# A change to a kernel

A Trainium2 kernel in raw Bass. Each change is traced through the code before it is run; then its result is given, and at the end why.

## The inputs

From the reference program:

~~~python
kernel_name = 'mk_seq_postln_d1_jaxref_r8_d0f9a2'
_drawn_inputs = setup_inputs
def setup_inputs(seed: int=0):
    np.random.seed(seed)
    _w = jnp.asarray
    def _L0_attn_setup():
        import jax, jax.numpy as jnp
        import numpy as np
        B, K, D = (8, 256, 128)
        INNER = 2 * D
        EPS = 1e-05
        def _silu(x):
            return x * jax.nn.sigmoid(x)
        key = jax.random.key(seed)
        k0, k1, k2, k3 = jax.random.split(key, 4)
        s_in = 1.0 / np.sqrt(D)
        s_inner = 1.0 / np.sqrt(INNER)
        return {'x': jax.random.normal(k0, (B, K, D), dtype=jnp.float32), 'w_norm': jnp.ones((D,), dtype=jnp.float32), 'W_in': (jax.random.normal(k1, (2 * INNER, D)) * s_in).astype(jnp.float32), 'W_dt': (jax.random.normal(k2, (INNER, INNER)) * s_inner).astype(jnp.float32), 'b_dt': jnp.zeros((INNER,), dtype=jnp.float32), 'W_out': (jax.random.normal(k3, (D, INNER)) * s_inner).astype(jnp.float32)}
    _L0_attn_in = _L0_attn_setup()
    def _L0_ffn_setup():
        import jax, jax.numpy as jnp
        import numpy as np
        def _binarize(w):
            alpha = jax.lax.stop_gradient(jnp.mean(jnp.abs(w), axis=1, keepdims=True))
            bw = alpha * jnp.sign(w)
            return w + jax.lax.stop_gradient(bw - w)
        key = jax.random.key(seed)
        k1, k2, k3, k4, k5 = jax.random.split(key, 5)
        D, H = (128, 512)
        x = jax.random.normal(k1, (64, 196, D), dtype=jnp.float32)
        w1 = jax.random.normal(k2, (H, D), dtype=jnp.float32) * 0.02
        b1 = jax.random.normal(k3, (H,), dtype=jnp.float32) * 0.02
        w2 = jax.random.normal(k4, (D, H), dtype=jnp.float32) * 0.02
        b2 = jax.random.normal(k5, (D,), dtype=jnp.float32) * 0.02
        return {'x': x, 'w1': w1, 'b1': b1, 'w2': w2, 'b2': b2}
    _L0_ffn_in = _L0_ffn_setup()
    _d = {'L0_attn_x': _L0_attn_in['x'], 'L0_attn_w_norm': _L0_attn_in['w_norm'], 'L0_attn_W_in': _L0_attn_in['W_in'], 'L0_attn_W_dt': _L0_attn_in['W_dt'], 'L0_attn_b_dt': _L0_attn_in['b_dt'], 'L0_attn_W_out': _L0_attn_in['W_out'], 'L0_ffn_w1': _L0_ffn_in['w1'], 'L0_ffn_b1': _L0_ffn_in['b1'], 'L0_ffn_w2': _L0_ffn_in['w2'], 'L0_ffn_b2': _L0_ffn_in['b2']}
    _x0 = _d['L0_attn_x']
    _d['L0_attn_x'] = jax.random.normal(jax.random.fold_in(jax.random.key(seed), 1), (8, 256, 128), dtype=_x0.dtype)
    del _x0
    return _d
def setup_inputs(seed=0):
    import zlib
    import numpy as np
    out = dict(_drawn_inputs(seed))
    spreads = {'L0_attn_w_norm': (1.0, 0.2), 'L0_attn_b_dt': (0.0, 0.8)}
    factors = {'L0_ffn_b1': 8.0, 'L0_ffn_b2': 2.785}
    for name, (base, spread) in spreads.items():
        noise = np.random.default_rng([zlib.crc32(name.encode()), seed]).standard_normal(out[name].shape)
        drawn = base * np.exp(spread * noise) if base else spread * noise
        out[name] = jnp.asarray(drawn.astype(out[name].dtype))
    for name, factor in factors.items():
        out[name] = (out[name] * factor).astype(out[name].dtype)
    return out
~~~

## The kernel

This version passes the check below.

~~~python
from contextlib import ExitStack
import concourse.bass as bass
from concourse import mybir
ALU = mybir.AluOpType
ACT = mybir.ActivationFunctionType
AX_X = mybir.AxisListType.X
F32 = mybir.dt.float32
F32R = mybir.dt.float32r
P = 128
RMS_EPS = 1e-5
LN_EPS = 1e-5
def gated_scan_then_binary_ffn(nc, x, w_norm, W_inT, W_dtT, b_dt, W_outT, w1, w1T, b1, w2, w2T, b2, out):
    TOK, D = x.shape
    INNER = W_dtT.shape[0]
    H = w1T.shape[1]
    SEQ = 256
    GT = 512
    G = TOK // GT
    J = GT // P
    B = GT // SEQ
    C = INNER // P
    HC = H // P
    assert D == P and GT % SEQ == 0 and TOK % GT == 0
    steps = [("u", 0, 0), ("u", 0, 1), ("z", 0, 0), ("z", 0, 1), ("l", 0, 1), ("l", 0, 0), ("u", 1, 0), ("u", 1, 1),
             ("z", 1, 1), ("l", 1, 1), ("u", 2, 1), ("l", 1, 0), ("u", 3, 1), ("u", 2, 0), ("z", 3, 0), ("l", 2, 1),
             ("z", 1, 0), ("l", 2, 0), ("z", 2, 1), ("z", 2, 0), ("u", 3, 0), ("z", 3, 1), ("l", 3, 0), ("h", 0, 3),
             ("h", 0, 2), ("h", 0, 1), ("h", 0, 0), ("l", 3, 1), ("h", 1, 2), ("h", 1, 1), ("h", 1, 3), ("h", 1, 0),
             ("h", 2, 2), ("h", 2, 3), ("h", 2, 0), ("h", 2, 1), ("h", 3, 2), ("h", 3, 3), ("h", 3, 0), ("h", 3, 1)]
    nth = {step: i for i, step in enumerate(steps)}
    assert len(nth) == G * (3 * C + HC)
    BANKS = 4
    PIECES = [[(0, 4)], [(0, 4)], [(0, 2), (2, 4)], [(0, 2), (2, 3), (3, 4)]]
    STORES = [(0, [0]), (2, [0]), (1, [0]), (2, [1]), (3, [0]), (3, [2]), (3, [1])]
    rows_order = [("s", 0, 0), ("a", 0, 0), ("s", 1, 0), ("s", 2, 0), ("y", 0, 0), ("s", 3, 0), ("y", 1, 0), ("y", 2,
                  0), ("y", 2, 1), ("y", 3, 0), ("y", 3, 2), ("y", 3, 1)]
    assert len(rows_order) == G + 1 + sum(len(p) for p in PIECES)
    ROW_BANKS = 2
    turns_order = [("x", 0, 0), ("x", 0, 1), ("x", 1, 0), ("x", 2, 0), ("x", 3, 0), ("x1", 0, 0), ("x1", 1, 0),
                   ("x1", 2, 0), ("x1", 3, 0)]
    assert len(turns_order) == 2 * G + 1
    TURN_BANKS = 2
    JH = J // 2
    HALF = JH * P
    squares_by_scalar = [3]
    squares_by_vector = [0, 1, 2]
    split_gate = {2}
    WARM = 10
    def unit(kind, g, piece=0):
        return rows_order.index((kind, g, piece))
    def tiles_before(g, i):
        leaving = [(of, piece) for kind, of, piece in rows_order if kind == "y"]
        return sum(PIECES[of][piece][1] - PIECES[of][piece][0] for of, piece in leaving[:leaving.index((g, i))])
    def turned(kind, g, half=0):
        return turns_order.index((kind, g, half))
    def read_last(kinds, g):
        return max(i for (kind, of, c), i in nth.items() if kind in kinds and of == g) + 1
    with ExitStack() as ctx:
        def sb(name, shape, dt=F32):
            return ctx.enter_context(nc.sbuf_tensor(name, shape, dt))
        def ps(name, shape):
            return ctx.enter_context(nc.psum_tensor(name, shape, F32))
        def sem(name):
            return ctx.enter_context(nc.semaphore(name))
        def by_group(name):
            return [sem(f"{name}{g}") for g in range(G)]
        def by_chunk(name):
            return [[sem(f"{name}{g}_{c}") for c in range(C)] for g in range(G)]
        def by_piece(name):
            return [[sem(f"{name}{g}_{i}") for i in range(len(PIECES[g]))] for g in range(G)]
        wnorm_sb = sb("wnorm_sb", [P, 1])
        win_sb = sb("win_sb", [P, 2 * INNER])
        win_hi = sb("win_hi", [P, 2 * INNER], F32R)
        win_lo = sb("win_lo", [P, 2 * INNER], F32R)
        wdt_sb = sb("wdt_sb", [P, C, INNER])
        wout_sb = sb("wout_sb", [P, C, D])
        bdt_sb = sb("bdt_sb", [P, C])
        half_bdt = sb("half_bdt", [P, C])
        wdt_hi = sb("wdt_hi", [P, C, INNER], F32R)
        wdt_lo = sb("wdt_lo", [P, C, INNER], F32R)
        w1T_sb = sb("w1T_sb", [P, H])
        sign1 = sb("sign1", [P, H], F32R)
        w1_sb = sb("w1_sb", [P, HC, D])
        sum1 = sb("sum1", [P, HC])
        alpha1 = sb("alpha1", [P, HC])
        b1_sb = sb("b1_sb", [P, HC])
        w2T_sb = sb("w2T_sb", [P, HC, D])
        sign2 = sb("sign2", [P, HC, D])
        w2_sb = sb("w2_sb", [P, H])
        sum2 = sb("sum2", [P, 1])
        diag2 = sb("diag2", [P, D])
        bw2T = sb("bw2T", [P, HC, D])
        b2_sb = sb("b2_sb", [P, D])
        ident = sb("ident", [P, P])
        ones = sb("ones", [P, P])
        minus_half = sb("minus_half", [P, J])
        x_sb = sb("x_sb", [P, G, J, D])
        square = sb("square", [P, 2, D])
        square_s = sb("square_s", [P, 2, D])
        sumsq = sb("sumsq", [P, G, J])
        meansq = sb("meansq", [P, G, J])
        rms_inv = sb("rms_inv", [P, G, J])
        xs = sb("xs", [P, 2, J, D])
        hT_hi = sb("hT_hi", [P, G, GT], F32R)
        hT_lo = sb("hT_lo", [P, G, GT], F32R)
        u = sb("u", [P, G, C, GT])
        z = sb("z", [P, G, C, GT])
        u_hi = sb("u_hi", [P, 2, C, GT], F32R)
        u_lo = sb("u_lo", [P, 2, C, GT], F32R)
        t = sb("t", [P, 2, C, GT])
        lam = sb("lam", [P, 2, C, GT])
        s = sb("s", [P, 2, C, GT])
        gated = z
        v1 = sb("v1", [P, G, J, D])
        stats1 = sb("stats1", [P, G, J, 6])
        stats2 = sb("stats2", [P, G, J, 6])
        mv1 = sb("mv1", [P, G, J, 2])
        vare1 = sb("vare1", [P, G, J])
        rstd1 = sb("rstd1", [P, G, J])
        shift1 = sb("shift1", [P, G, J])
        x1 = sb("x1", [P, G, J, D])
        x1T_hi = sb("x1T_hi", [P, 2, GT], F32R)
        x1T_lo = sb("x1T_lo", [P, 2, GT], F32R)
        hid = sb("hid", [P, 2, HC, GT])
        v2 = sb("v2", [P, G, J, D])
        mv2 = sb("mv2", [P, G, J, 2])
        vare2 = sb("vare2", [P, G, J])
        rstd2 = sb("rstd2", [P, G, J])
        shift2 = sb("shift2", [P, G, J])
        y = v2
        turn = [ps(f"turn{i}", [P, GT]) for i in range(TURN_BANKS)]
        rows = [ps(f"rows{i}", [P, J, D]) for i in range(ROW_BANKS)]
        wide = [ps(f"wide{i}", [P, GT]) for i in range(BANKS)]
        x_in = by_group("x_in")
        x_rest_in = sem("x_rest_in")
        win_in = [sem(f"win_in_{kind}") for kind in "uz"]
        winhi_ready = [sem(f"winhi_ready_{kind}") for kind in "uz"]
        winlo_ready = [sem(f"winlo_ready_{kind}") for kind in "uz"]
        wnorm_in, wdt_in, wout_in, bdt_in = (sem(n) for n in ("wnorm_in", "wdt_in", "wout_in", "bdt_in"))
        w1_in, w1T_in, b1_in, w2_in, w2T_in, b2_in = (
            sem(n) for n in ("w1_in", "w1T_in", "b1_in", "w2_in", "w2T_in", "b2_in"))
        zeroed = sem("zeroed")
        ident_ready = sem("ident_ready")
        power_ready = sem("power_ready")
        ones_ready = sem("ones_ready")
        meansq_ready = sem("meansq_ready")
        averaged = sem("averaged")
        sumsq_ready = sem("sumsq_ready")
        rms_ready = by_group("rms_ready")
        xs_ready = by_group("xs_ready")
        turn_ready = sem("turn_ready")
        turn_taken = sem("turn_taken")
        hThi_ready = by_group("hThi_ready")
        chunk_ready = sem("chunk_ready")
        chunk_taken = sem("chunk_taken")
        half_bdt_ready = sem("half_bdt_ready")
        lam_ready = by_chunk("lam_ready")
        wdthi_ready = sem("wdthi_ready")
        wdtlo_ready = sem("wdtlo_ready")
        uhi_ready = {g: [sem(f"uhi_ready{g}_{c}") for c in range(C)] for g in split_gate}
        ulo_ready = {g: [sem(f"ulo_ready{g}_{c}") for c in range(C)] for g in split_gate}
        drive_ready = by_chunk("drive_ready")
        scan_done = by_chunk("scan_done")
        gated_ready = by_group("gated_ready")
        rows_ready = sem("rows_ready")
        rows_taken = sem("rows_taken")
        stats1_done = sem("stats1_done")
        stats2_done = sem("stats2_done")
        var1_ready = sem("var1_ready")
        var2_ready = sem("var2_ready")
        vare1_ready = sem("vare1_ready")
        vare2_ready = by_piece("vare2_ready")
        rstd1_ready = sem("rstd1_ready")
        rstd2_ready = by_piece("rstd2_ready")
        shift1_ready = by_group("shift1_ready")
        shift2_ready = by_piece("shift2_ready")
        x1_ready = by_group("x1_ready")
        x1b_ready = by_group("x1b_ready")
        x1hi_ready = sem("x1hi_ready")
        sign1_ready = sem("sign1_ready")
        sign2_ready = sem("sign2_ready")
        sum1_ready = sem("sum1_ready")
        sum2_ready = sem("sum2_ready")
        diag2_ready = sem("diag2_ready")
        alpha1_ready = sem("alpha1_ready")
        y_ready = by_piece("y_ready")
        stored = sem("stored")
        block = ctx.enter_context(nc.Block())
        x_dram = x.rearrange("(g j p) d -> g p j d", p=P, j=J)
        out_dram = out.rearrange("(g j p) d -> g p j d", p=P, j=J)
        def of_half(columns, half):
            return columns[:, half * HALF:(half + 1) * HALF]
        def of_kind(weights, i):
            return weights[:, i * INNER:(i + 1) * INNER]
        def offset(dst, mean, rstd):
            return nc.vector.scalar_tensor_tensor(out=dst, in0=mean, scalar=-1.0, in1=rstd, op0=ALU.mult, op1=ALU.mult)
        @block.sync
        def _(sp):
            def load_x(g):
                sp.dma_start(x_sb[:, g], x_dram[g]).then_inc(x_in[g], 16)
            sp.dma_start(x_sb[:, 0, 0:JH], x_dram[0][:, 0:JH]).then_inc(x_in[0], 16)
            sp.dma_start(win_sb[:, 0:INNER], W_inT[:, 0:INNER]).then_inc(win_in[0], 16)
            sp.dma_start(x_sb[:, 0, JH:J], x_dram[0][:, JH:J]).then_inc(x_rest_in, 16)
            sp.dma_start(win_sb[:, INNER:2 * INNER], W_inT[:, INNER:2 * INNER]).then_inc(win_in[1], 16)
            load_x(1)
            sp.dma_start(wdt_sb[:], W_dtT.rearrange("(c p) n -> p c n", p=P)).then_inc(wdt_in, 16)
            load_x(2)
            load_x(3)
            sp.dma_start(wout_sb[:], W_outT.rearrange("(c p) n -> p c n", p=P)).then_inc(wout_in, 16)
            sp.dma_start(w1T_sb[:], w1T).then_inc(w1T_in, 16)
            sp.dma_start(w2T_sb[:], w2T.rearrange("(c p) d -> p c d", p=P)).then_inc(w2T_in, 16)
            sp.dma_start(w2_sb[:], w2).then_inc(w2_in, 16)
            sp.dma_start(w1_sb[:], w1.rearrange("(c p) d -> p c d", p=P)).then_inc(w1_in, 16)
            sp.dma_start(b1_sb[:], b1).then_inc(b1_in, 16)
            sp.dma_start(b2_sb[:], b2.to_broadcast([P, D])).then_inc(b2_in, 16)
            for g, pieces in STORES:
                for i in pieces:
                    sp.wait_ge(y_ready[g][i], 1)
                a, b = PIECES[g][pieces[0]][0], PIECES[g][pieces[-1]][1]
                sp.dma_start(out_dram[g][:, a:b], y[:, g, a:b]).then_inc(stored, 16)
            sp.wait_ge(stored, 16 * len(STORES))
        @block.gpsimd
        def _(pool):
            nc.gpsimd.memset(ones[:], 1.0).then_inc(ones_ready, 1)
            nc.gpsimd.memset(ident[:], 0.0).then_inc(zeroed, 1)
            nc.gpsimd.memset(minus_half[:], -0.5).then_inc(power_ready, 1)
            pool.wait_ge(zeroed, 1)
            nc.gpsimd.affine_select(out=ident[:], in_=ident[:], compare_op=ALU.not_equal, fill=1.0, base=0,
                                    pattern=[[-1, P]], channel_multiplier=1).then_inc(ident_ready, 1)
            pool.wait_ge(power_ready, 1)
            def inverse_rms(g, a=0, b=J):
                if g in squares_by_scalar:
                    pool.wait_ge(sumsq_ready, J * (1 + squares_by_scalar.index(g)))
                    nc.gpsimd.tensor_scalar(meansq[:, g], sumsq[:, g], 1.0 / D, RMS_EPS, ALU.mult,
                                            ALU.add).then_inc(averaged, 1)
                    pool.wait_ge(averaged, 1 + squares_by_scalar.index(g))
                else:
                    pool.wait_ge(meansq_ready, J * squares_by_vector.index(g) + b)
                nc.gpsimd.tensor_tensor(rms_inv[:, g, a:b], meansq[:, g, a:b], minus_half[:, a:b],
                                        ALU.pow).then_inc(rms_ready[g], b - a)
            def inverse_deviation1(g):
                pool.wait_ge(vare1_ready, g + 1)
                nc.gpsimd.tensor_tensor(rstd1[:, g], vare1[:, g], minus_half[:], ALU.pow).then_inc(rstd1_ready, 1)
            def inverse_deviation2(g, i):
                a, b = PIECES[g][i]
                pool.wait_ge(vare2_ready[g][i], 1)
                nc.gpsimd.tensor_tensor(rstd2[:, g, a:b], vare2[:, g, a:b], minus_half[:, a:b],
                                        ALU.pow).then_inc(rstd2_ready[g][i], 1)
            def accumulate_b2(g):
                pool.wait_ge(b2_in, 16)
                pool.wait_ge(turn_ready, turned("x1", g) + 1)
                pool.dma_start(x1[:, g], b2_sb[:, None, :].to_broadcast([P, J, D]),
                               accum_op=ALU.add).then_inc(x1b_ready[g], 16)
            inverse_rms(0, 0, 2)
            inverse_rms(0, 2, 4)
            inverse_rms(1)
            inverse_rms(3)
            inverse_rms(2)
            inverse_deviation1(0)
            accumulate_b2(0)
            inverse_deviation1(1)
            accumulate_b2(1)
            inverse_deviation1(2)
            accumulate_b2(2)
            inverse_deviation2(0, 0)
            inverse_deviation1(3)
            accumulate_b2(3)
            inverse_deviation2(1, 0)
            inverse_deviation2(2, 0)
            inverse_deviation2(2, 1)
            inverse_deviation2(3, 0)
            inverse_deviation2(3, 2)
            inverse_deviation2(3, 1)
        @block.scalar
        def _(act):
            def split_in(i):
                act.wait_ge(win_in[i], 16)
                act.wait_ge(wnorm_in, 16)
                nc.scalar.activation(of_kind(win_hi, i), of_kind(win_sb, i), ACT.Copy,
                                     scale=wnorm_sb[:, 0:1]).then_inc(winhi_ready[i], 1)
            def halve_bdt():
                act.wait_ge(bdt_in, 16)
                nc.scalar.activation(half_bdt[:], bdt_sb[:], ACT.Copy, scale=0.5).then_inc(half_bdt_ready, 1)
            def split_dt():
                act.wait_ge(wdt_in, 16)
                nc.scalar.activation(wdt_hi[:], wdt_sb[:], ACT.Copy).then_inc(wdthi_ready, 1)
            def sign_w1():
                act.wait_ge(w1T_in, 16)
                nc.scalar.activation(sign1[:], w1T_sb[:], ACT.Sign).then_inc(sign1_ready, 1)
            def sign_w2():
                act.wait_ge(w2T_in, 16)
                nc.scalar.activation(sign2[:], w2T_sb[:], ACT.Sign).then_inc(sign2_ready, 1)
            def x_high(g):
                n = turned("x", g)
                act.wait_ge(turn_ready, n + 1)
                nc.scalar.activation(hT_hi[:, g], turn[n % TURN_BANKS][:], ACT.Copy).then_inc(hThi_ready[g], 1)
            def x_high_first(half):
                n = turned("x", 0, half)
                act.wait_ge(turn_ready, n + 1)
                nc.scalar.activation(of_half(hT_hi[:, 0], half), turn[n % TURN_BANKS][:, 0:HALF],
                                     ACT.Copy).then_inc(hThi_ready[0], 1)
            def take(key, dst, func, **more):
                i = nth[key]
                act.wait_ge(chunk_ready, i + 1)
                nc.scalar.activation(dst, wide[i % BANKS][:], func, **more).then_inc(chunk_taken, 1)
            def silu(kind, g, c):
                take((kind, g, c), {"u": u, "z": z}[kind][:, g, c], ACT.Silu)
            def gate(g, c):
                if g >= 2:
                    act.wait_ge(drive_ready[g - 2][c], 1)
                    act.wait_ge(lam_ready[g - 2][c], 1)
                act.wait_ge(half_bdt_ready, 1)
                take(("l", g, c), t[:, g % 2, c], ACT.Tanh, scale=0.5, bias=half_bdt[:, c:c + 1])
            def lambdas(g, c):
                if g >= 2:
                    act.wait_ge(scan_done[g - 2][c], B)
                act.wait_ge(chunk_taken, nth["l", g, c] + 1)
                nc.scalar.activation(lam[:, g % 2, c], t[:, g % 2, c], ACT.Copy, bias=0.5,
                                     scale=0.5).then_inc(lam_ready[g][c], 1)
            def sums_of_squares(g):
                act.wait_ge(x_in[g], 16)
                n = J * squares_by_scalar.index(g)
                for j in range(J):
                    if n + j >= 2:
                        act.wait_ge(sumsq_ready, n + j - 1)
                    nc.scalar.activation(square_s[:, j % 2], x_sb[:, g, j], ACT.Square,
                                         accum_out=sumsq[:, g, j:j + 1]).then_inc(sumsq_ready, 1)
            def scale_rows(g):
                act.wait_ge(rms_ready[g], J)
                if g >= 2:
                    act.wait_ge(turn_ready, turned("x", g - 2, 1 if g == 2 else 0) + 1)
                for j in range(J):
                    nc.scalar.activation(xs[:, g % 2, j], x_sb[:, g, j], ACT.Copy,
                                         scale=rms_inv[:, g, j:j + 1]).then_inc(xs_ready[g], 1)
            def layernorm1(g, half):
                act.wait_ge(shift1_ready[g], 1)
                for j in range(half * JH, (half + 1) * JH):
                    nc.scalar.activation(x1[:, g, j], v1[:, g, j], ACT.Identity, scale=rstd1[:, g, j:j + 1],
                                         bias=shift1[:, g, j:j + 1]).then_inc(x1_ready[g], 1)
            def u_high(g, c):
                act.wait_ge(chunk_taken, nth["u", g, c] + 1)
                if g >= 2 and g - 2 in split_gate:
                    act.wait_ge(chunk_ready, read_last("l", g - 2))
                nc.scalar.activation(u_hi[:, g % 2, c], u[:, g, c], ACT.Copy).then_inc(uhi_ready[g][c], 1)
            def x1_high(g):
                n = turned("x1", g)
                act.wait_ge(turn_ready, n + 1)
                if g >= 2:
                    act.wait_ge(chunk_ready, read_last("h", g - 2))
                nc.scalar.activation(x1T_hi[:, g % 2], turn[n % TURN_BANKS][:], ACT.Copy).then_inc(x1hi_ready, 1)
            def gelu(g, c):
                if g >= 2:
                    act.wait_ge(rows_ready, max(unit("y", g - 2, i) for i in range(len(PIECES[g - 2]))) + 1)
                act.wait_ge(b1_in, 16)
                act.wait_ge(alpha1_ready, 1)
                take(("h", g, c), hid[:, g % 2, c], ACT.Gelu, scale=alpha1[:, c:c + 1], bias=b1_sb[:, c:c + 1])
            def layernorm2(g, i):
                act.wait_ge(shift2_ready[g][i], 1)
                a, b = PIECES[g][i]
                for j in range(a, b):
                    last = nc.scalar.activation(y[:, g, j], v2[:, g, j], ACT.Identity,
                                                scale=rstd2[:, g, j:j + 1], bias=shift2[:, g, j:j + 1])
                last.then_inc(y_ready[g][i], 1)
            nc.scalar.preload_act_table(ACT.Silu)
            act.dma_start(wnorm_sb[:], w_norm).then_inc(wnorm_in, 16)
            act.dma_start(bdt_sb[:], b_dt).then_inc(bdt_in, 16)
            split_in(0)
            halve_bdt()
            split_in(1)
            x_high_first(0)
            split_dt()
            x_high_first(1)
            sums_of_squares(3)
            silu("u", 0, 0)
            silu("u", 0, 1)
            silu("z", 0, 0)
            sign_w2()
            sign_w1()
            silu("z", 0, 1)
            gate(0, 1)
            x_high(1)
            lambdas(0, 1)
            gate(0, 0)
            x_high(2)
            silu("u", 1, 0)
            lambdas(0, 0)
            silu("u", 1, 1)
            x_high(3)
            silu("z", 1, 1)
            gate(1, 1)
            silu("u", 2, 1)
            lambdas(1, 1)
            u_high(2, 1)
            gate(1, 0)
            lambdas(1, 0)
            silu("u", 3, 1)
            silu("u", 2, 0)
            u_high(2, 0)
            silu("z", 3, 0)
            gate(2, 1)
            silu("z", 1, 0)
            gate(2, 0)
            lambdas(2, 0)
            silu("z", 2, 1)
            layernorm1(0, 1)
            layernorm1(0, 0)
            silu("z", 2, 0)
            silu("u", 3, 0)
            x1_high(0)
            silu("z", 3, 1)
            nc.scalar.preload_act_table(ACT.Gelu)
            gate(3, 0)
            gelu(0, 3)
            lambdas(3, 0)
            gelu(0, 2)
            gelu(0, 1)
            layernorm1(1, 1)
            gelu(0, 0)
            gate(3, 1)
            x1_high(1)
            layernorm1(2, 0)
            layernorm1(2, 1)
            gelu(1, 2)
            x1_high(2)
            gelu(1, 1)
            gelu(1, 3)
            gelu(1, 0)
            gelu(2, 2)
            gelu(2, 3)
            gelu(2, 0)
            gelu(2, 1)
            layernorm2(0, 0)
            x1_high(3)
            gelu(3, 2)
            gelu(3, 3)
            gelu(3, 0)
            gelu(3, 1)
            layernorm2(1, 0)
            layernorm2(2, 1)
        @block.tensor
        def _(pe):
            def turn_bank(n):
                if n >= TURN_BANKS:
                    pe.wait_ge(turn_taken, n - TURN_BANKS + 1)
                return turn[n % TURN_BANKS]
            def turn_x(g):
                n = turned("x", g)
                dst = turn_bank(n)
                for j in range(J):
                    pe.wait_ge(xs_ready[g], j + 1)
                    last = nc.tensor.transpose(dst[:, j * P:(j + 1) * P], xs[:, g % 2, j], ident[:])
                last.then_inc(turn_ready, 1)
            def turn_x_first(half):
                n = turned("x", 0, half)
                dst = turn_bank(n)
                for i in range(JH):
                    j = half * JH + i
                    pe.wait_ge(xs_ready[0], j + 1)
                    last = nc.tensor.transpose(dst[:, i * P:(i + 1) * P], xs[:, 0, j], ident[:])
                last.then_inc(turn_ready, 1)
            def bank(key):
                i = nth[key]
                if i >= BANKS:
                    pe.wait_ge(chunk_taken, i - BANKS + 1)
                return wide[i % BANKS][:]
            def project_in(kind, g, c):
                e = "uz".index(kind) * INNER + c * P
                dst = bank((kind, g, c))
                pe.wait_ge(hThi_ready[g], 1)
                nc.tensor.matmul(dst, win_hi[:, e:e + P], hT_hi[:, g], start=True, stop=False)
                nc.tensor.matmul(dst, win_lo[:, e:e + P], hT_hi[:, g], start=False, stop=False)
                pe.wait_ge(turn_taken, turned("x", g) + 1)
                nc.tensor.matmul(dst, win_hi[:, e:e + P], hT_lo[:, g], start=False, stop=True).then_inc(chunk_ready, 1)
            def project_first_high(kind, c, half):
                i = "uz".index(kind)
                e = i * INNER + c * P
                dst = of_half(bank((kind, 0, c)), half)
                pe.wait_ge(winhi_ready[i], 1)
                pe.wait_ge(hThi_ready[0], half + 1)
                nc.tensor.matmul(dst, win_hi[:, e:e + P], of_half(hT_hi[:, 0], half), start=(half == 0), stop=False)
                pe.wait_ge(winlo_ready[i], 1)
                nc.tensor.matmul(dst, win_lo[:, e:e + P], of_half(hT_hi[:, 0], half), start=False, stop=False)
            def project_first_low(kind, c, half):
                e = "uz".index(kind) * INNER + c * P
                dst = of_half(wide[nth[kind, 0, c] % BANKS][:], half)
                pe.wait_ge(turn_taken, turned("x", 0, half) + 1)
                last = nc.tensor.matmul(dst, win_hi[:, e:e + P], of_half(hT_lo[:, 0], half), start=False, stop=(half == 1))
                if half == 1:
                    last.then_inc(chunk_ready, 1)
            def project_gate_by_parts(g, c):
                dst = bank(("l", g, c))
                at = slice(c * P, (c + 1) * P)
                pe.wait_ge(wdthi_ready, 1)
                pe.wait_ge(wdtlo_ready, 1)
                for k in range(C):
                    pe.wait_ge(uhi_ready[g][k], 1)
                    nc.tensor.matmul(dst, wdt_lo[:, k, at], u_hi[:, g % 2, k], start=(k == 0), stop=False)
                    nc.tensor.matmul(dst, wdt_hi[:, k, at], u_hi[:, g % 2, k], start=False, stop=False)
                for k in range(C):
                    pe.wait_ge(ulo_ready[g][k], 1)
                    last = nc.tensor.matmul(dst, wdt_hi[:, k, at], u_lo[:, g % 2, k], start=False, stop=(k == C - 1))
                last.then_inc(chunk_ready, 1)
            def project_gate(g, c):
                pe.wait_ge(wdt_in, 16)
                dst = bank(("l", g, c))
                parts = sorted(range(C), key=lambda k: nth["u", g, k])
                for k in parts:
                    pe.wait_ge(chunk_taken, nth["u", g, k] + 1)
                    last = nc.tensor.matmul(dst, wdt_sb[:, k, c * P:(c + 1) * P], u[:, g, k],
                                            start=(k == parts[0]), stop=(k == parts[-1]))
                last.then_inc(chunk_ready, 1)
            def free_rows(n):
                if n >= ROW_BANKS:
                    pe.wait_ge(rows_taken, n - ROW_BANKS + 1)
                return rows[n % ROW_BANKS]
            def project_out(g):
                pe.wait_ge(wout_in, 16)
                dst = free_rows(unit("s", g))
                pe.wait_ge(gated_ready[g], 1)
                for j in range(J):
                    for k in range(C):
                        last = nc.tensor.matmul(dst[:, j], gated[:, g, k, j * P:(j + 1) * P], wout_sb[:, k],
                                                start=(k == 0), stop=(k == C - 1))
                last.then_inc(rows_ready, 1)
            def turn_x1(g):
                dst = turn_bank(turned("x1", g))
                pe.wait_ge(x1_ready[g], J)
                for j in range(J):
                    last = nc.tensor.transpose(dst[:, j * P:(j + 1) * P], x1[:, g, j], ident[:])
                last.then_inc(turn_ready, 1)
            def ffn_in(g, c):
                pe.wait_ge(sign1_ready, 1)
                dst = bank(("h", g, c))
                w = sign1[:, c * P:(c + 1) * P]
                pe.wait_ge(x1hi_ready, g + 1)
                nc.tensor.matmul(dst, w, x1T_hi[:, g % 2], start=True, stop=False)
                pe.wait_ge(turn_taken, turned("x1", g) + 1)
                nc.tensor.matmul(dst, w, x1T_lo[:, g % 2], start=False, stop=True).then_inc(chunk_ready, 1)
            def ffn_out(g, piece):
                n = unit("y", g, piece)
                pe.wait_ge(rows_taken, unit("a", 0) + 1)
                dst = free_rows(n)
                pe.wait_ge(chunk_taken, read_last("h", g))
                a, b = PIECES[g][piece]
                for j in range(a, b):
                    for c in range(HC):
                        last = nc.tensor.matmul(dst[:, j - a], hid[:, g % 2, c, j * P:(j + 1) * P], bw2T[:, c],
                                                start=(c == 0), stop=(c == HC - 1))
                last.then_inc(rows_ready, 1)
            def spread_scales():
                pe.wait_ge(ones_ready, 1)
                pe.wait_ge(diag2_ready, 1)
                nc.tensor.matmul(free_rows(unit("a", 0))[:, 0], ones[:], diag2[:], start=True,
                                 stop=True).then_inc(rows_ready, 1)
            def busy(n):
                for i in range(n):
                    nc.tensor.matmul(wide[0][:, 0:P], ones[:], ones[:], start=True, stop=True)
            pe.wait_ge(ones_ready, 1)
            busy(WARM)
            pe.wait_ge(ident_ready, 1)
            turn_x_first(0)
            turn_x_first(1)
            project_first_high("u", 0, 0)
            project_first_high("u", 1, 0)
            project_first_low("u", 0, 0)
            project_first_low("u", 1, 0)
            project_first_high("z", 0, 0)
            project_first_high("u", 1, 1)
            project_first_high("z", 1, 0)
            project_first_high("u", 0, 1)
            project_first_high("z", 0, 1)
            project_first_low("u", 0, 1)
            project_first_low("z", 1, 0)
            project_first_low("z", 0, 0)
            project_first_low("u", 1, 1)
            project_first_high("z", 1, 1)
            project_first_low("z", 0, 1)
            turn_x(1)
            project_first_low("z", 1, 1)
            project_gate(0, 1)
            project_gate(0, 0)
            turn_x(2)
            project_in("u", 1, 0)
            project_in("u", 1, 1)
            turn_x(3)
            project_in("z", 1, 1)
            project_gate(1, 1)
            project_in("u", 2, 1)
            project_gate(1, 0)
            project_in("u", 3, 1)
            project_in("u", 2, 0)
            project_out(0)
            spread_scales()
            project_in("z", 3, 0)
            project_gate_by_parts(2, 1)
            project_in("z", 1, 0)
            project_gate_by_parts(2, 0)
            project_in("z", 2, 1)
            project_in("z", 2, 0)
            project_out(1)
            project_in("u", 3, 0)
            turn_x1(0)
            project_in("z", 3, 1)
            project_gate(3, 0)
            ffn_in(0, 3)
            ffn_in(0, 2)
            project_out(2)
            ffn_in(0, 1)
            ffn_in(0, 0)
            project_gate(3, 1)
            turn_x1(1)
            ffn_out(0, 0)
            ffn_in(1, 2)
            ffn_in(1, 1)
            turn_x1(2)
            ffn_in(1, 3)
            ffn_in(1, 0)
            project_out(3)
            ffn_in(2, 2)
            ffn_in(2, 3)
            ffn_in(2, 0)
            ffn_in(2, 1)
            ffn_out(1, 0)
            turn_x1(3)
            ffn_out(2, 0)
            ffn_in(3, 2)
            ffn_in(3, 3)
            ffn_in(3, 0)
            ffn_in(3, 1)
            ffn_out(2, 1)
            ffn_out(3, 0)
            ffn_out(3, 2)
            ffn_out(3, 1)
        @block.vector
        def _(dve):
            def mean_squares(g, a=0, b=J):
                dve.wait_ge(x_rest_in if g == 0 and a > 0 else x_in[g], 16)
                n = J * squares_by_vector.index(g)
                for j in range(a, b):
                    if n + j >= 2:
                        dve.wait_ge(meansq_ready, n + j - 1)
                    nc.vector.tensor_tensor_reduce(square[:, j % 2], x_sb[:, g, j], x_sb[:, g, j], 1.0 / D, RMS_EPS,
                                                   ALU.mult, ALU.add, meansq[:, g, j:j + 1]).then_inc(meansq_ready, 1)
            def split_in_low(i):
                dve.wait_ge(wnorm_in, 16)
                dve.wait_ge(winhi_ready[i], 1)
                nc.vector.scalar_tensor_tensor(out=of_kind(win_lo, i), in0=of_kind(win_sb, i), scalar=wnorm_sb[:, 0:1],
                                               in1=of_kind(win_hi, i).bitcast(F32), op0=ALU.mult,
                                               op1=ALU.subtract).then_inc(winlo_ready[i], 1)
            def scale_rows(g, a=0, b=J):
                dve.wait_ge(rms_ready[g], b)
                if g >= 2:
                    dve.wait_ge(turn_ready, turned("x", g - 2, 1 if g == 2 else 0) + 1)
                nc.vector.tensor_tensor(xs[:, g % 2, a:b], x_sb[:, g, a:b],
                                        rms_inv[:, g, a:b, None].to_broadcast([P, b - a, D]),
                                        ALU.mult).then_inc(xs_ready[g], b - a)
            def x_low(g):
                n = turned("x", g)
                dve.wait_ge(hThi_ready[g], 1)
                nc.vector.tensor_tensor(hT_lo[:, g], turn[n % TURN_BANKS][:], hT_hi[:, g].bitcast(F32),
                                        ALU.subtract).then_inc(turn_taken, 1)
            def x_low_first(half):
                n = turned("x", 0, half)
                dve.wait_ge(hThi_ready[0], half + 1)
                nc.vector.tensor_tensor(of_half(hT_lo[:, 0], half), turn[n % TURN_BANKS][:, 0:HALF],
                                        of_half(hT_hi[:, 0].bitcast(F32), half),
                                        ALU.subtract).then_inc(turn_taken, 1)
            def lambdas(g, c):
                if g >= 2:
                    dve.wait_ge(scan_done[g - 2][c], B)
                dve.wait_ge(chunk_taken, nth["l", g, c] + 1)
                nc.vector.tensor_scalar(lam[:, g % 2, c], t[:, g % 2, c], 0.5, 0.5, ALU.mult,
                                        ALU.add).then_inc(lam_ready[g][c], 1)
            def u_high(g, c):
                dve.wait_ge(chunk_taken, nth["u", g, c] + 1)
                if g >= 2 and g - 2 in split_gate:
                    dve.wait_ge(chunk_ready, read_last("l", g - 2))
                nc.vector.tensor_copy(u_hi[:, g % 2, c], u[:, g, c]).then_inc(uhi_ready[g][c], 1)
            def u_low(g, c):
                dve.wait_ge(uhi_ready[g][c], 1)
                if g >= 2 and g - 2 in split_gate:
                    dve.wait_ge(chunk_ready, read_last("l", g - 2))
                nc.vector.tensor_tensor(u_lo[:, g % 2, c], u[:, g, c], u_hi[:, g % 2, c].bitcast(F32),
                                        ALU.subtract).then_inc(ulo_ready[g][c], 1)
            def split_dt_low():
                dve.wait_ge(wdthi_ready, 1)
                nc.vector.tensor_tensor(wdt_lo[:], wdt_sb[:], wdt_hi[:].bitcast(F32),
                                        ALU.subtract).then_inc(wdtlo_ready, 1)
            def drive(g, c):
                if g >= 2:
                    dve.wait_ge(gated_ready[g - 2], 1)
                dve.wait_ge(chunk_taken, nth["u", g, c] + 1)
                dve.wait_ge(chunk_taken, nth["l", g, c] + 1)
                nc.vector.scalar_tensor_tensor(out=s[:, g % 2, c], in0=t[:, g % 2, c], scalar=1.0, in1=u[:, g, c],
                                               op0=ALU.subtract, op1=ALU.mult).then_inc(drive_ready[g][c], 1)
            def scan(g, c):
                dve.wait_ge(lam_ready[g][c], 1)
                dve.wait_ge(drive_ready[g][c], 1)
                for b in range(B):
                    at = slice(b * SEQ, (b + 1) * SEQ)
                    nc.vector.tensor_tensor_scan(s[:, g % 2, c, at], lam[:, g % 2, c, at], s[:, g % 2, c, at],
                                                 0.0, ALU.mult, ALU.subtract).then_inc(scan_done[g][c], 1)
            def gate_out(g):
                for c in range(C):
                    dve.wait_ge(scan_done[g][c], B)
                dve.wait_ge(chunk_taken, read_last("z", g))
                nc.vector.tensor_tensor(gated[:, g], s[:, g % 2], z[:, g], ALU.mult).then_inc(gated_ready[g], 1)
            def residual1(g):
                n = unit("s", g)
                dve.wait_ge(x_in[g], 16)
                dve.wait_ge(rows_ready, n + 1)
                nc.vector.scalar_tensor_tensor(out=v1[:, g], in0=x_sb[:, g], scalar=4.0, in1=rows[n % ROW_BANKS][:],
                                               op0=ALU.mult, op1=ALU.add).then_inc(rows_taken, 1)
            def statistics1(g):
                dve.wait_ge(rows_taken, unit("s", g) + 1)
                for j in range(J):
                    nc.vector.bn_stats(stats1[:, g, j], v1[:, g, j]).then_inc(stats1_done, 1)
                for j in range(J):
                    dve.wait_ge(stats1_done, J * g + j + 1)
                    nc.vector.bn_aggr(mv1[:, g, j], stats1[:, g, j]).then_inc(var1_ready, 1)
                dve.wait_ge(var1_ready, J * (g + 1))
                nc.vector.tensor_scalar(vare1[:, g], mv1[:, g, :, 1], 4.0 * LN_EPS, None, ALU.add).then_inc(vare1_ready, 1)
            def offset1(g):
                dve.wait_ge(rstd1_ready, g + 1)
                offset(shift1[:, g], mv1[:, g, :, 0], rstd1[:, g]).then_inc(shift1_ready[g], 1)
            def layernorm1(g, half):
                dve.wait_ge(rstd1_ready, g + 1)
                for j in range(half * JH, (half + 1) * JH):
                    nc.vector.tensor_scalar(x1[:, g, j], v1[:, g, j], mv1[:, g, j, 0:1], rstd1[:, g, j:j + 1],
                                            ALU.subtract, ALU.mult).then_inc(x1_ready[g], 1)
            def x1_low(g):
                n = turned("x1", g)
                dve.wait_ge(x1hi_ready, g + 1)
                if g >= 2:
                    dve.wait_ge(chunk_ready, read_last("h", g - 2))
                nc.vector.tensor_tensor(x1T_lo[:, g % 2], turn[n % TURN_BANKS][:], x1T_hi[:, g % 2].bitcast(F32),
                                        ALU.subtract).then_inc(turn_taken, 1)
            def residual2(g, i):
                n = unit("y", g, i)
                a, b = PIECES[g][i]
                dve.wait_ge(x1b_ready[g], 16)
                dve.wait_ge(rows_ready, n + 1)
                nc.vector.tensor_tensor(v2[:, g, a:b], x1[:, g, a:b], rows[n % ROW_BANKS][:, 0:b - a],
                                        ALU.add).then_inc(rows_taken, 1)
            def statistics2(g, i):
                a, b = PIECES[g][i]
                dve.wait_ge(rows_taken, unit("y", g, i) + 1)
                n = tiles_before(g, i)
                for j in range(a, b):
                    nc.vector.bn_stats(stats2[:, g, j], v2[:, g, j]).then_inc(stats2_done, 1)
                for j in range(a, b):
                    dve.wait_ge(stats2_done, n + j - a + 1)
                    nc.vector.bn_aggr(mv2[:, g, j], stats2[:, g, j]).then_inc(var2_ready, 1)
                dve.wait_ge(var2_ready, n + b - a)
                nc.vector.tensor_scalar(vare2[:, g, a:b], mv2[:, g, a:b, 1], LN_EPS, None,
                                        ALU.add).then_inc(vare2_ready[g][i], 1)
            def offset2(g, i):
                a, b = PIECES[g][i]
                dve.wait_ge(rstd2_ready[g][i], 1)
                offset(shift2[:, g, a:b], mv2[:, g, a:b, 0], rstd2[:, g, a:b]).then_inc(shift2_ready[g][i], 1)
            def layernorm2(g, i):
                a, b = PIECES[g][i]
                dve.wait_ge(rstd2_ready[g][i], 1)
                for j in range(a, b):
                    last = nc.vector.tensor_scalar(y[:, g, j], v2[:, g, j], mv2[:, g, j, 0:1], rstd2[:, g, j:j + 1],
                                                   ALU.subtract, ALU.mult)
                last.then_inc(y_ready[g][i], 1)
            def scales_of_w1():
                dve.wait_ge(w1_in, 16)
                nc.vector.tensor_reduce(sum1[:], w1_sb[:], AX_X, ALU.add,
                                        apply_absolute_value=True).then_inc(sum1_ready, 1)
                dve.wait_ge(sum1_ready, 1)
                nc.vector.tensor_scalar(alpha1[:], sum1[:], 1.0 / D, None, ALU.mult).then_inc(alpha1_ready, 1)
            def sums_of_w2():
                dve.wait_ge(w2_in, 16)
                nc.vector.tensor_reduce(sum2[:], w2_sb[:], AX_X, ALU.add,
                                        apply_absolute_value=True).then_inc(sum2_ready, 1)
            def diagonal_of_sums():
                dve.wait_ge(ident_ready, 1)
                dve.wait_ge(sum2_ready, 1)
                nc.vector.tensor_scalar(diag2[:], ident[:], sum2[:, 0:1], None, ALU.mult).then_inc(diag2_ready, 1)
            def binarise_w2():
                n = unit("a", 0)
                dve.wait_ge(rows_ready, n + 1)
                dve.wait_ge(sign2_ready, 1)
                nc.vector.scalar_tensor_tensor(out=bw2T[:], in0=sign2[:], scalar=1.0 / H,
                                               in1=rows[n % ROW_BANKS][:, 0:1].to_broadcast([P, HC, D]),
                                               op0=ALU.mult, op1=ALU.mult).then_inc(rows_taken, 1)
            mean_squares(0, 0, 2)
            mean_squares(0, 2, 4)
            scale_rows(0, 0, 2)
            split_in_low(0)
            scale_rows(0, 2, 4)
            mean_squares(1)
            x_low_first(0)
            split_in_low(1)
            split_dt_low()
            x_low_first(1)
            scale_rows(1)
            mean_squares(2)
            sums_of_w2()
            scale_rows(3)
            diagonal_of_sums()
            scale_rows(2)
            scales_of_w1()
            x_low(1)
            drive(0, 1)
            drive(0, 0)
            scan(0, 1)
            scan(0, 0)
            x_low(2)
            gate_out(0)
            drive(1, 1)
            x_low(3)
            scan(1, 1)
            u_low(2, 1)
            drive(1, 0)
            scan(1, 0)
            u_low(2, 0)
            residual1(0)
            binarise_w2()
            statistics1(0)
            drive(2, 1)
            gate_out(1)
            offset1(0)
            drive(2, 0)
            lambdas(2, 1)
            scan(2, 0)
            scan(2, 1)
            residual1(1)
            gate_out(2)
            x1_low(0)
            statistics1(1)
            drive(3, 0)
            scan(3, 0)
            offset1(1)
            residual1(2)
            layernorm1(1, 0)
            statistics1(2)
            lambdas(3, 1)
            drive(3, 1)
            x1_low(1)
            offset1(2)
            scan(3, 1)
            residual2(0, 0)
            gate_out(3)
            statistics2(0, 0)
            x1_low(2)
            residual1(3)
            offset2(0, 0)
            statistics1(3)
            layernorm1(3, 0)
            layernorm1(3, 1)
            residual2(1, 0)
            x1_low(3)
            statistics2(1, 0)
            residual2(2, 0)
            statistics2(2, 0)
            offset2(1, 0)
            residual2(2, 1)
            layernorm2(2, 0)
            statistics2(2, 1)
            residual2(3, 0)
            statistics2(3, 0)
            offset2(2, 1)
            residual2(3, 2)
            residual2(3, 1)
            statistics2(3, 2)
            statistics2(3, 1)
            layernorm2(3, 0)
            layernorm2(3, 2)
            layernorm2(3, 1)
def kernel(L0_attn_x, L0_attn_w_norm, L0_attn_W_in, L0_attn_W_dt, L0_attn_b_dt, L0_attn_W_out,
           L0_ffn_w1, L0_ffn_b1, L0_ffn_w2, L0_ffn_b2):
    import numpy as _np
    import concourse.bacc as _bacc
    from concourse import mybir as _mybir
    from concourse.bass_utils import run_bass_kernel_spmd as _run
    def columns(v):
        return _np.asarray(v).reshape(-1, P).T
    shape = _np.asarray(L0_attn_x).shape
    laid_out = {
        "x": _np.asarray(L0_attn_x).reshape(-1, shape[-1]),
        "w_norm": columns(L0_attn_w_norm),
        "W_inT": _np.asarray(L0_attn_W_in).T,
        "W_dtT": _np.asarray(L0_attn_W_dt).T,
        "b_dt": columns(L0_attn_b_dt),
        "W_outT": _np.asarray(L0_attn_W_out).T,
        "w1": _np.asarray(L0_ffn_w1),
        "w1T": _np.asarray(L0_ffn_w1).T,
        "b1": columns(L0_ffn_b1),
        "w2": _np.asarray(L0_ffn_w2),
        "w2T": _np.asarray(L0_ffn_w2).T,
        "b2": _np.asarray(L0_ffn_b2).reshape(1, -1),
    }
    nc = _bacc.Bacc("TRN2", target_bir_lowering=False, num_devices=1)
    arrays, args = {}, []
    for name, a in laid_out.items():
        a = _np.ascontiguousarray(a)
        arrays[f"in_{name}"] = a
        args.append(nc.dram_tensor(f"in_{name}", a.shape, _mybir.dt.from_np(a.dtype), kind="ExternalInput").ap())
    args.append(nc.dram_tensor("out_y", laid_out["x"].shape, _mybir.dt.float32, kind="ExternalOutput").ap())
    gated_scan_then_binary_ffn(nc, *args)
    r = _run(nc, [arrays], core_ids=[0])
    return r.results[0]["out_y"].reshape(shape)
~~~

## The check

Each version is built for the chip and then run in the instruction-level simulator with its race detector on. The run must end, and the outputs must be finite and agree with the reference within bounds. A version can fail by a data race, a semaphore race, a deadlock, NaN or inf, wrong values, a read of memory that it has not written, or a refusal by the build. The simulator fills memory that was never written with NaN and refuses most reads of bytes that still belong to an earlier tile.

## Change 1, to the kernel above

~~~diff
--- before.py
+++ after.py
@@ -105,7 +105,8 @@
         u = sb("u", [P, G, C, GT])
         z = sb("z", [P, G, C, GT])
         u_hi = sb("u_hi", [P, 2, C, GT], F32R)
-        u_lo = sb("u_lo", [P, 2, C, GT], F32R)
+        u_lo = sb("u_lo", [P, 2, C, GT])
+        wdt_nhi = sb("wdt_nhi", [P, C, INNER], F32R)
         t = sb("t", [P, 2, C, GT])
         lam = sb("lam", [P, 2, C, GT])
         s = sb("s", [P, 2, C, GT])
@@ -155,6 +156,7 @@
         half_bdt_ready = sem("half_bdt_ready")
         lam_ready = by_chunk("lam_ready")
         wdthi_ready = sem("wdthi_ready")
+        ucopy = [sem('ucopy0'), sem('ucopy1')]
         wdtlo_ready = sem("wdtlo_ready")
         uhi_ready = {g: [sem(f"uhi_ready{g}_{c}") for c in range(C)] for g in split_gate}
         ulo_ready = {g: [sem(f"ulo_ready{g}_{c}") for c in range(C)] for g in split_gate}
@@ -212,6 +214,9 @@
             sp.dma_start(w1_sb[:], w1.rearrange("(c p) d -> p c d", p=P)).then_inc(w1_in, 16)
             sp.dma_start(b1_sb[:], b1).then_inc(b1_in, 16)
             sp.dma_start(b2_sb[:], b2.to_broadcast([P, D])).then_inc(b2_in, 16)
+            for c in (1, 0):
+                sp.wait_ge(chunk_taken, nth["u", 2, c] + 1)
+                sp.dma_start(u_lo[:, 0, c], u[:, 2, c]).then_inc(ucopy[c], 16)
             for g, pieces in STORES:
                 for i in pieces:
                     sp.wait_ge(y_ready[g][i], 1)
@@ -255,6 +260,10 @@
             inverse_rms(1)
             inverse_rms(3)
             inverse_rms(2)
+            for c in (1, 0):
+                pool.wait_ge(uhi_ready[2][c], 1)
+                pool.wait_ge(ucopy[c], 16)
+                pool.dma_start(u_lo[:, 0, c], u_hi[:, 0, c].bitcast(F32), accum_op=ALU.add).then_inc(ulo_ready[2][c], 16)
             inverse_deviation1(0)
             accumulate_b2(0)
             inverse_deviation1(1)
@@ -283,6 +292,7 @@
             def split_dt():
                 act.wait_ge(wdt_in, 16)
                 nc.scalar.activation(wdt_hi[:], wdt_sb[:], ACT.Copy).then_inc(wdthi_ready, 1)
+                nc.scalar.activation(wdt_nhi[:], wdt_sb[:], ACT.Copy, scale=-1.0).then_inc(wdthi_ready, 1)
             def sign_w1():
                 act.wait_ge(w1T_in, 16)
                 nc.scalar.activation(sign1[:], w1T_sb[:], ACT.Sign).then_inc(sign1_ready, 1)
@@ -340,7 +350,7 @@
                 act.wait_ge(chunk_taken, nth["u", g, c] + 1)
                 if g >= 2 and g - 2 in split_gate:
                     act.wait_ge(chunk_ready, read_last("l", g - 2))
-                nc.scalar.activation(u_hi[:, g % 2, c], u[:, g, c], ACT.Copy).then_inc(uhi_ready[g][c], 1)
+                nc.scalar.activation(u_hi[:, g % 2, c], u[:, g, c], ACT.Copy, scale=-1.0).then_inc(uhi_ready[g][c], 1)
             def x1_high(g):
                 n = turned("x1", g)
                 act.wait_ge(turn_ready, n + 1)
@@ -489,15 +499,15 @@
             def project_gate_by_parts(g, c):
                 dst = bank(("l", g, c))
                 at = slice(c * P, (c + 1) * P)
-                pe.wait_ge(wdthi_ready, 1)
+                pe.wait_ge(wdthi_ready, 2)
                 pe.wait_ge(wdtlo_ready, 1)
                 for k in range(C):
                     pe.wait_ge(uhi_ready[g][k], 1)
                     nc.tensor.matmul(dst, wdt_lo[:, k, at], u_hi[:, g % 2, k], start=(k == 0), stop=False)
-                    nc.tensor.matmul(dst, wdt_hi[:, k, at], u_hi[:, g % 2, k], start=False, stop=False)
+                    nc.tensor.matmul(dst, wdt_nhi[:, k, at], u_hi[:, g % 2, k], start=False, stop=False)
                 for k in range(C):
-                    pe.wait_ge(ulo_ready[g][k], 1)
-                    last = nc.tensor.matmul(dst, wdt_hi[:, k, at], u_lo[:, g % 2, k], start=False, stop=(k == C - 1))
+                    pe.wait_ge(ulo_ready[g][k], 16)
+                    last = nc.tensor.matmul(dst, wdt_hi[:, k, at], u_lo[:, g % 2, k].bitcast(F32R), start=False, stop=(k == C - 1))
                 last.then_inc(chunk_ready, 1)
             def project_gate(g, c):
                 pe.wait_ge(wdt_in, 16)
@@ -683,7 +693,7 @@
                                         ALU.subtract).then_inc(ulo_ready[g][c], 1)
             def split_dt_low():
                 dve.wait_ge(wdthi_ready, 1)
-                nc.vector.tensor_tensor(wdt_lo[:], wdt_sb[:], wdt_hi[:].bitcast(F32),
+                nc.vector.tensor_tensor(wdt_lo[:], wdt_hi[:].bitcast(F32), wdt_sb[:],
                                         ALU.subtract).then_inc(wdtlo_ready, 1)
             def drive(g, c):
                 if g >= 2:
@@ -812,10 +822,8 @@
             drive(1, 1)
             x_low(3)
             scan(1, 1)
-            u_low(2, 1)
             drive(1, 0)
             scan(1, 0)
-            u_low(2, 0)
             residual1(0)
             binarise_w2()
             statistics1(0)
~~~

### Trace

1. Hunks in order.
- `u_lo` becomes plain F32. New `wdt_nhi` is [P, C, INNER] F32R.
- New semaphores `ucopy0` and `ucopy1`.
- Sync: two copies `u[:, 2, c]` -> `u_lo[:, 0, c]`, +16 on `ucopy[c]`.
- Gpsimd: two accumulating DMAs add `u_hi[:, 0, c]` into `u_lo[:, 0, c]`, +16 on `ulo_ready[2][c]`.
- Scalar `split_dt`: a second activation into `wdt_nhi`, so `wdthi_ready` reaches 2.
- Scalar `u_high`: scale -1.0.
- Tensor `project_gate_by_parts`: waits 2 and 16, reads `wdt_nhi`, and reads `u_lo` bitcast to F32R.
- Vector `split_dt_low`: operands swapped. `u_low(2, 1)` and `u_low(2, 0)` are removed.

2. Space. `wdt_nhi` takes 2*256*4 = 2048 bytes per partition. The large tensors (`u`, `z` and `hid` at 16384 each, eleven of 8192, and the weights) come to roughly 185000 bytes, so the new total is near 187000. The trn2 budget is about 208 KiB, or 212992 bytes, which leaves far more than 5 KiB. The semaphores count to 135 before the change and 137 after, against the 256 on the core, of which some are reserved.

3. Signs. `u_hi` = -h, with h the rounded u. `wdt_nhi` = -H. `wdt_lo` is now `wdt_hi - wdt_sb` = -L. The three products are (-L)(-h) = Lh, (-H)(-h) = Hh, and H times `u_lo`. `u_lo` holds u after the copy and u + (-h) = u - h after the accumulate. The sum is Lh + Hh + H(u-h), the former value. Does another reader of a negated buffer keep the old sign? `u_hi` and `wdt_lo` are read only in `project_gate_by_parts`, called for group 2 alone (`split_gate = {2}`). `wdt_hi` keeps its sign and still multiplies `u_lo`. The vector form of `u_high`, left unnegated, is never called.

4. The Sync copies. The loop runs c = 1, then c = 0. `nth["u", 2, 1]` = 10, so the first wait is `chunk_taken` >= 11. `nth["u", 2, 0]` = 13, so the second is >= 14. `chunk_taken` is raised only by scalar `take`, whose calls follow `steps`: u31 is index 12 and u20 is 13. So 14 means that the activation writing `u[:, 2, 0]` completed. Nothing rewrites `u` later. Both source and destination are F32, so no cast is asked of the Sync queue. The destination has no earlier writer or reader.

5. The accumulating DMA. The Trainium skill's DMA page warns that an accumulate reads its destination and writes it later, with nothing holding the bytes in between. Can the plain copy overlap it? `pool.wait_ge(ucopy[c], 16)` stands before it, with one semaphore per copy, and the full 16 means all data landed. `pool.wait_ge(uhi_ready[2][c], 1)` covers the source. The two accumulates write different c ranges. The source is bitcast to F32, so types match, and accumulate belongs on the gpsimd queue. Each destination element is named once.

6. Completion seen by tensor. `ulo_ready[2][k]` has a single incrementer now, +16, and the wait is 16. An older wait of 1 on it exists only in uncalled `u_low`. `u_hi` is not overwritten after group 2, since group 3 uses `project_gate`, so the DMA read of `u_hi` has no later writer.

7. `wdthi_ready`. Two increments come from scalar. Vector waits for 1 and reads `wdt_hi` only. Could the second activation satisfy that wait first? The PSUM page states that the ScalarE queue is strict FIFO, and each increment is attached to its own activation, so value 1 belongs to `wdt_hi`. Tensor waits for 2 before reading `wdt_nhi`. `wdt_sb` is stable after `wdt_in`. Repeated calls for (2,1) and (2,0) see a value that stays at 2.

8. Deadlock question: gpsimd now blocks on `uhi_ready[2][0]` before `inverse_deviation1(0)`. Scalar reaches `u_high(2, 0)` after `silu("u", 2, 0)`; before that it needs `drive`, `lam` and scans of groups 0 and 1, projections, and `rms_ready`. The pool issued all `inverse_rms` calls earlier, group 2 included. Scalar's first `layernorm1(0, 1)` comes later. Tensor reaches `project_in("u", 2, 0)` before `project_out(0)`. Vector before `residual1(0)` waits on no `rstd1`. So the wait is met. Then `offset1(0)` waits on `rstd1_ready`, and vector has issued `drive(2, 1)` before it, which needs `chunk_taken` >= 16, i.e. the l(2,1) matmuls and both accumulates. Those are issued before `inverse_deviation1(0)`. No cycle. Sync has only stores after its new waits, and all its loads are already issued.

9. Removed waits. `u_low` carried `uhi_ready[2][c]` on vector. Did a later vector access lean on it? `residual1(0)` waits for `x_in` and `rows_ready`. `binarise_w2` waits for `rows_ready` and `sign2_ready`. `drive(2, 1)` has waits for `gated_ready[0]`, `chunk_taken` 11 and `chunk_taken` 16. All of them name their own producers.

10. Operand type of the last product. `u_lo[...].bitcast(F32R)` now reads bytes that a DMA wrote as F32, where before vector wrote them through an F32R tensor. Numerically, any rounding in the array touches only the small remainder u-h, negligible beside the bounds. Whether a builder check demands that an F32R matmul operand come from an instruction that writes F32R cannot be settled here: the Trainium skill does not say, and no printed line shows it. Both operands remain F32R in the matmul, size 4 bytes, start aligned. This remains the open risk.

11. PSUM for (2,1) and (2,0): start at k == 0 on the first matmul, all others start=False, stop at k = C-1 of the second loop. Six matmuls of 512 columns go into one bank, as before, with the bank guarded by `bank(...)`.

12. Weighing. No race, hang, unwritten read or sign error was found. The riskiest new access is the accumulate into `u_lo`, closed by `pool.wait_ge(ucopy[c], 16)` and, on the reader side, by `pe.wait_ge(ulo_ready[g][k], 16)`. The residual doubt is a build refusal over the unrounded F32R operand. The forecast is that the version passes.

Verdict before the run: it passes the check (chance of passing: 62 in 100).

### Result

The version passed the check.

## Why change 1 passed

A near version failed with a semaphore race:

~~~text
SemaphoreRace: PE (I-564) waits for semaphore $156 uhi_ready2_0 >= 1, which can be met by SP (I-70) (incremented it to 16) and also by Activation (I-226) (incremented it to 17): on hardware the wait may pass after either.
~~~

From that version to this one:

~~~diff
--- before.py
+++ after.py
@@ -157,5 +157,5 @@
         lam_ready = by_chunk("lam_ready")
         wdthi_ready = sem("wdthi_ready")
-        ucopy = sem('ucopy')
+        ucopy = [sem('ucopy0'), sem('ucopy1')]
         wdtlo_ready = sem("wdtlo_ready")
         uhi_ready = {g: [sem(f"uhi_ready{g}_{c}") for c in range(C)] for g in split_gate}
@@ -217,5 +217,5 @@
             for c in (1, 0):
                 sp.wait_ge(chunk_taken, nth["u", 2, c] + 1)
-                sp.dma_start(u_lo[:, 0, c], u[:, 2, c]).then_inc(uhi_ready[2][c], 16)
+                sp.dma_start(u_lo[:, 0, c], u[:, 2, c]).then_inc(ucopy[c], 16)
             for g, pieces in STORES:
                 for i in pieces:
@@ -262,5 +262,6 @@
             inverse_rms(2)
             for c in (1, 0):
-                pool.wait_ge(uhi_ready[2][c], 17)
+                pool.wait_ge(uhi_ready[2][c], 1)
+                pool.wait_ge(ucopy[c], 16)
                 pool.dma_start(u_lo[:, 0, c], u_hi[:, 0, c].bitcast(F32), accum_op=ALU.add).then_inc(ulo_ready[2][c], 16)
             inverse_deviation1(0)
~~~

The easiest break is the wait that tensor makes before reading `u_hi`: `pe.wait_ge(uhi_ready[g][k], 1)`. It is sound only if any other increment of that semaphore is ordered after this wait or after the increment by scalar's `u_high`.

In the near version the Sync copy of `u` into `u_lo` also raised it, by 16. The copy and scalar's activation both start once `chunk_taken` passes the same count, and nothing orders them. The message names exactly that: the wait for `uhi_ready2_0 >= 1` can be met by SP (16) or by Activation (17). Met by SP, tensor would read `u_hi[:, 0, 0]` before scalar wrote it. Pool's `wait_ge(uhi_ready[2][c], 17)` covered both producers, but tensor's wait did not. That rule comes from the message: a wait must not be satisfiable by different unordered increments.

Here `then_inc(ucopy[c], 16)` gives each copy its own semaphore, and pool waits for both facts separately: `uhi_ready[2][c]` at 1 and `ucopy[c]` at 16. The second wait also keeps the plain copy from overlapping the accumulate, which the Trainium skill's DMA page says must wait for the earlier DMA. Tensor's wait of 16 on `ulo_ready[g][k]` then has one incrementer. The signs agree: (-L)(-h) + (-H)(-h) + H(u-h).

On a chip. No chip run of this version is shown, and a pass in the simulator leaves that open.

The trace in hindsight. The forecast was right. Step 5 decided most of it: "one semaphore per copy", with the full 16 awaited before the accumulate. It did not state that `uhi_ready[2][c]` keeps a single incrementer, which is the fact the near run turns on.

Step 8 is false in one place: "it needs `drive`, `lam` and scans of groups 0 and 1". Before `u_high(2, 0)` the group 1 scans and `drive(1, 0)` are not needed. `project_in("u", 3, 1)` needs `x_low(3)`, which vector issues after `gate_out(0)` and `drive(1, 1)` but before `scan(1, 1)`. The conclusion of no cycle stands.

Step 6 is false where it says that an older wait of 1 on `ulo_ready` exists in uncalled `u_low`. That function waits on `uhi_ready` and only increments `ulo_ready`; the older wait of 1 stood in `project_gate_by_parts`, where the change raises it to 16. Step 3 is false where it says that `u_hi` is read only in `project_gate_by_parts`: the accumulating DMA reads it too, as steps 3 and 6 themselves use, and its sign there is the one needed.

The result closes step 10's open risk for this version: the build accepted the F32 `u_lo`, written here by DMAs alone, bitcast to F32R. It also shows that the added tensor fits in SBUF, though not the estimated total itself.

To carry over. When a new DMA copy is added beside an existing producer, check every wait on the semaphore it raises, including small thresholds on other engines: a sum such as 17 covers both producers for the waiter that asks for it, but does not make sound a smaller wait that either unordered producer can meet.
